# A change to a kernel

A Trainium2 kernel in raw Bass. Each change is traced through the code before it is run; then its result is given, and at the end why.

## The inputs

The reference program's inputs, by name, type and shape:

~~~text
L0_attn_a_x: float32 [8, 256, 128]
L0_attn_a_Wq: float32 [128, 128]
L0_attn_a_Wk: float32 [128, 128]
L0_attn_a_Wv: float32 [128, 128]
L0_attn_a_Wg: float32 [128, 128]
L0_attn_a_Wo: float32 [128, 128]
L0_attn_a_gamma: float32 [128]
L0_attn_a_beta: float32 [128]
L0_attn_b_Wq: float32 [128, 128]
L0_attn_b_Wk: float32 [128, 128]
L0_attn_b_Wv: float32 [128, 128]
L0_attn_b_u: float32 [16, 8]
L0_attn_b_v: float32 [16, 8]
L0_attn_b_Wo: float32 [128, 128]
L0_attn_b_bo: float32 [128]
L0_ffn_w1s: float32 [128, 512]
L0_ffn_w2s: float32 [128, 512]
L0_ffn_w3s: float32 [512, 128]
L0_ffn_W1: float32 [8, 128, 512]
L0_ffn_W2: float32 [8, 128, 512]
L0_ffn_W3: float32 [8, 512, 128]
L0_ffn_Wg: float32 [128, 8]
~~~

## The kernel

This version passes the check below. Parts that the changes do not touch are left out, as marked.

~~~python
from contextlib import ExitStack
import numpy as np
import concourse.bass as bass
from concourse import mybir
ALU = mybir.AluOpType
ACT = mybir.ActivationFunctionType
AX_X = mybir.AxisListType.X
F32 = mybir.dt.float32
BF16 = mybir.dt.bfloat16
U8 = mybir.dt.uint8
U32 = mybir.dt.uint32
I32 = mybir.dt.int32
P = 128
BATCH, SEQ, D = 8, 256, 128
TOK = BATCH * SEQ
NT = TOK // P
QT = SEQ // P
H, DH = 16, 8
# ... lines 19 to 30 left out
SCALE = float(DH) ** -0.5
# ... lines 32 to 35 left out
HG = 4
UPB = QT * (H // HG)
UNITS = BATCH * UPB
BODY = 2 * UPB
# ... lines 40 to 53 left out
class Signal:
    def __init__(self, sem, start=0):
        self.sem, self.start = sem, start
    def item(self, n):
        return n + (self.start + 1)
    def spare(self, n, ring):
        return n + (self.start + 1 - ring)
    def moved(self, n):
        return 16 * n + self.start
def build_program(nc, x_in, weights, spread_w, consts, rows, positions, row96,
                  token_ids, clear_row, w1, w2, w3, w1s, w2s, w3s, out, last_phase=4):
    with ExitStack() as ctx:
        def sb(name, shape, dt=F32):
            return ctx.enter_context(nc.sbuf_tensor(name, shape, dt))
        def signal(name, start=0):
            return Signal(ctx.enter_context(nc.semaphore(name)), start)
        def dram(name, shape, dt=F32):
            return nc.dram_tensor(name, shape, dt, kind="Internal").ap()
        def take_in(eng):
            eng.sem_inc(waits_taken.sem, 1)
        x = sb("x", [P, NT, D])
        xn = sb("xn", [P, NT, ROWW])
        xT = sb("xT", [P, TOK + P])
        W = sb("W", [P, W_ALL])
        C = sb("C", [P, C_ALL])
        w12 = sb("w12", [P, NE + 1, 2 * INTER])
        w3t = sb("w3t", [P, NE + 1, KI, D])
        stats = sb("stats", [P, NT, 6])
        mean_var = sb("mean_var", [P, NT, 2])
        spread = sb("spread", [P, 3, NT])
        cb = sb("cb", [P, 4, P], BF16)
        crow = sb("crow", [P, ROWW])
        one8b = sb("one8b", [P, NT * NE], BF16)
        slotu = sb("slotu", [P, NT], U32)
        slot_ids = sb("slot_ids", [P, SLOT_TILES], U32)
# ... lines 89 to 94 stand in the diff
        msk = sb("msk", [P, 2, HG, P], U8)
        rowb = sb("rowb", [P, 2, D])
        rpos = sb("rpos", [DH, 2, SEQ])
        rpb = sb("rpb", [DH, 3, SEQ], BF16)
        arena = sb("arena", [P, 24700])
        used = [0]
        def cut(*shape, dt=F32):
# ... lines 102 to 113 left out
        wv = cut(DH * P)
# ... lines 115 to 128 left out
        vnext = cut(NT, D)
# ... lines 130 to 138 left out
        osb, otok, t4 = cut(2 * HG, P), cut(2, H, 9), cut(2, D)
# ... lines 140 to 145 left out
        on = xn[:, :, 0:D]
# ... lines 147 to 162 left out
        dve_order = signal("dve_order")
        steps = [0]
# ... lines 165 to 171 left out
        a_qk, a_gate = signal("a_qk", 2), signal("a_gate", 1)
        a_value = signal("a_value")
        a_kv = signal("a_kv", 4)
        a_state = signal("a_state", 4)
        a_read = signal("a_read", 4)
# ... lines 177 to 196 left out
        e_back = per_layer("e_back", 16 * st)
        f_back, f_done = list(zip(*[per_layer(f"back{c}", 16) for c in range(NC)])), per_layer("done", NC)
        b_proj, b_raw = signal("b_proj"), signal("b_raw")
        b_rot, b_rotp = signal("b_rot"), signal("b_rotp")
        b_hi, b_mid = signal("b_hi"), signal("b_mid")
        b_rest, b_restp = signal("b_rest"), signal("b_restp")
        b_low, b_lowp = signal("b_low"), signal("b_lowp")
# ... lines 204 to 210 stand in the diff
        s_exp = signal("s_exp", 8)
        s_turn, s_col = signal("s_turn", 4), signal("s_col", 4)
        s_av, s_avc = signal("s_av", 2), signal("s_avc", 1)
# ... lines 214 to 219 stand in the diff
        N_BATCH = 4 * len(RUNS) + 1
        def rests(c):
            k = c % 2
            return raw[:, k, 0], raw[:, k, 3], rot[:, k, 0], rot[:, k, 2]
        block = ctx.enter_context(nc.Block())
        @block.sync
        def _(sp):
            def load(dst, src, sig):
                sp.dma_start(dst, src).then_inc(sig.sem, 16)
# ... lines 229 to 243 left out
            load(rowb[:, 0], rows[0:1, :].to_broadcast([P, D]), b_here)
            load(rowb[:, 1], rows[1:2, :].to_broadcast([P, D]), b_here)
            load(rpos[:, 0], positions, b_here)
            rows_v = slot_rows.rearrange("(s p) d -> s p d", p=P)
            def clear(f):
                sp.wait_ge(clear_here.sem, clear_here.moved(1))
                load(slot_rows.rearrange("(s p) d -> p s d", p=P),
                     crow[:].rearrange("p (a d) -> p a d", a=1).to_broadcast([P, SLOT_TILES, ROWW]), f_cleared[f])
            clear(0)
            def ffn(f):
# ... lines 254 to 258 left out
                with sp.Fori(1, SLOT_TILES // 4) as i:
                    for k in range(4):
                        sp.wait_ge(e_turn[f].sem, e_turn[f].spare(i * 4 + k, 4))
# ... lines 262 to 274 left out
            if last_phase >= 3:
                sp.wait_ge(b_pos.sem, b_pos.item(3))
                def repeated(part, run):
                    rows, wide = part.shape
# ... lines 279 to 321 left out
                with sp.Fori(1, BATCH // 2) as i:
                    for par in range(2):
                        sp.wait_ge(s_scores.sem, s_scores.spare(i * BODY + ((par + 1) * UPB - 1), BODY))
# ... lines 325 to 336 left out
        def _(pe):
# ... lines 338 to 348 left out
            with pe.Fori(0, NC) as c:
                pe.wait_ge(ln_cols[0].sem, ln_cols[0].item(c))
                for j, w in enumerate((W_Q, W_K, W_G)):
                    if j < 2:
                        pe.wait_ge(a_qk.sem, a_qk.spare(c * 2 + j, 2))
                    else:
                        pe.wait_ge(a_gate.sem, a_gate.spare(c, 1))
# ... lines 356 to 358 left out
            def spread(c, e):
                pe.wait_ge(a_kv.sem, a_kv.spare(c * DH + e, 4))
                nc.tensor.matmul(PS[:, e % 4], wv[:, e * P:(e + 1) * P], xT[:, bass.ts(c, CH)],
                                 start=True, stop=True).then_inc(a_value.sem, 1)
            def summed(c, g):
                pe.wait_ge(a_read.sem, a_read.item(c * DH + 4 * g + 3))
                if g == 0:
                    pe.wait_ge(a_y.sem, a_y.spare(c, 1))
# ... lines 367 to 383 left out
            pe.wait_ge(a_kv.sem, a_kv.item(NC * DH - 1))
# ... lines 385 to 399 left out
            def ffn(f, l):
# ... lines 401 to 407 left out
                def shared_out(c, k):
                    pe.wait_ge(f_hid[f].sem, f_hid[f].item(c * KI + k))
                    if k == 0:
                        pe.wait_ge(f_res[f].sem, f_res[f].spare(c, 1))
# ... lines 412 to 416 left out
                def shared_step(c, k):
                    pe.wait_ge(f_gelu[f].sem, f_gelu[f].spare(c * KI + k, 2))
                    nc.tensor.matmul(PS[:, k % 2], w12[:, NE, k * P:(k + 1) * P], xT[:, bass.ts(c, CH)],
                                     start=True, stop=True).then_inc(f_gate[f].sem, 1)
                    pe.wait_ge(f_hid[f].sem, f_hid[f].spare(c * KI + k, 2))
                    nc.tensor.matmul(PS[:, 2 + k % 2], w12[:, NE, INTER + k * P:INTER + (k + 1) * P],
                                     xT[:, bass.ts(c, CH)], start=True, stop=True).then_inc(f_up[f].sem, 1)
# ... lines 424 to 451 left out
                def gate(s, k, e):
                    pe.wait_ge(e_col[f].sem, e_col[f].item(s))
                    pe.wait_ge(e_gelu[f].sem, e_gelu[f].spare(s, 2))
                    nc.tensor.matmul(PS[:, k % 2], xrT[:, k], w12[:, e, 0:INTER],
                                     start=True, stop=True).then_inc(e_gate[f].sem, 1)
                def up(s, k, e):
                    pe.wait_ge(e_hid[f].sem, e_hid[f].spare(s, 2))
                    nc.tensor.matmul(PS[:, 2 + k % 2], xrT[:, k], w12[:, e, INTER:2 * INTER],
                                     start=True, stop=True).then_inc(e_up[f].sem, 1)
                def turn_hidden(s, k):
                    pe.wait_ge(e_hid[f].sem, e_hid[f].item(s))
                    pe.wait_ge(e_hcol[f].sem, e_hcol[f].spare(s, 2))
# ... lines 464 to 466 left out
                def down(s, k, e):
                    pe.wait_ge(e_hcol[f].sem, e_hcol[f].item(s))
                    pe.wait_ge(e_row[f].sem, e_row[f].spare(s, 1))
# ... lines 470 to 475 left out
                def step(i, k, word, j0, s_min=None):
                    s = i * 4 + k
                    free_run = s_min is None
                    if free_run or s_min + 1 < SLOT_TILES:
                        turn_in(s + 1, (k + 1) % 4)
                    enters = free_run or s_min < SLOT_TILES
                    if enters:
                        gate(s, k % 4, expert_of(word, k - j0))
                    if free_run or s_min >= 2:
                        down(s - 2, (k - 2) % 4, expert_of(word, k - 2 - j0))
                    if enters:
                        up(s, k % 4, expert_of(word, k - j0))
                    if free_run or 1 <= s_min < SLOT_TILES + 1:
                        turn_hidden(s - 1, (k - 1) % 4)
# ... lines 490 to 508 left out
            def attention():
# ... lines 510 to 533 left out
                def scores(i, k, tile_out):
                    u = i * BODY + k
                    k = k % BODY
                    par, qt, hg = k // UPB, (k // HG) % QT, k % HG
# ... lines 538 to 541 left out
                    def all_keys():
                        for a in range(HG):
                            h = HG * hg + a
                            if a % 2 == 0:
                                pe.wait_ge(s_exp.sem, s_exp.spare(u * HG + (a + 1), 2 * HG))
# ... lines 547 to 555 left out
                    def other_side():
                        pe.wait_ge(s_pick.sem, s_pick.spare(u, 1))
                        if tile_out is not None:
                            pe.wait_ge(s_otc.sem, s_otc.item(tile_out))
# ... lines 560 to 578 left out
                def turn(u, k):
                    k = k % BODY
                    for a in range(HG):
                        pe.wait_ge(s_exp.sem, s_exp.item(u * HG + a))
                        if a % 2 == 0:
                            pe.wait_ge(s_col.sem, s_col.spare(u * 2 + a // 2, 2))
# ... lines 585 to 589 left out
                def weigh(i, k):
                    u = i * BODY + k
                    k = k % BODY
                    par, hg = k // UPB, k % HG
# ... lines 594 to 596 left out
                    pe.wait_ge(s_avc.sem, s_avc.spare(u, 1))
# ... lines 598 to 605 left out
                    ins.then_inc(s_av.sem, 1)
                def turn_out(i, k, u_min):
                    pe.wait_ge(s_avc.sem, s_avc.item(i * BODY + (k - 5)))
                    pe.wait_ge(s_otc.sem, s_otc.spare(i * (BODY // HG) + (k - 8) // HG, 1))
                    pe.wait_ge(s_pick.sem, s_pick.item(i * BODY + (k - 1) if u_min is None else min(u_min, UNITS) - 1))
# ... lines 611 to 613 left out
                def step(i, k, u_min=None):
                    u = i * BODY + k
                    free_run = u_min is None
                    turns = k % HG == 0 and (free_run or u_min >= 8)
                    if turns:
                        turn_out(i, k, u_min)
                    if free_run or u_min < UNITS:
                        tile_out = i * (BODY // HG) + (k - 8) // HG if turns else None
                        if k >= BODY:
                            scores(i + 1, k - BODY, tile_out)
                        else:
                            scores(i, k, tile_out)
                    if free_run or 2 <= u_min < UNITS + 2:
                        turn(u - 2, k - 2)
                    if free_run or 3 <= u_min < UNITS + 3:
                        weigh(i, k - 3) if k - 3 < BODY else weigh(i + 1, k - 3 - BODY)
                for k in range(5):
                    step(0, k, k)
                with pe.Fori(0, UNITS // BODY - 1) as i:
                    for k in range(5, BODY + 5):
                        step(i, k)
                last = UNITS // BODY - 1
                for k in range(5, BODY + 5):
                    step(last, k, last * BODY + k)
                for n in range(NT):
                    if n % 4 == 0:
                        pe.wait_ge(t_on.sem, t_on.item(n + 3))
                    ins = nc.tensor.transpose(PS[:, n // 4, (n % 4) * P:(n % 4 + 1) * P], on[:, n], ident)
# ... lines 642 to 646 left out
                    ins = nc.tensor.matmul(PS[:, 4 + n // 4, (n % 4) * P:(n % 4 + 1) * P], onT[:, n * P:(n + 1) * P],
                                           W[:, W_BO:W_BO + D], start=True, stop=True)
                    if n % 4 == 3:
                        ins.then_inc(b_out.sem, 1)
            if last_phase >= 3:
                attention()
            if last_phase >= 4:
# ... lines 654 to 660 stand in the diff
                steps[0] += 1
                return 1
            nc.vector.memset(xT[:, TOK:TOK + P], 0.0).then_inc(pad_set.sem, 1)
            def norm_begin(l, c, src):
                for n in range(4 * c, 4 * c + 4):
                    nc.vector.bn_stats(stats[:, n], src(n)).then_inc(dve_order.sem, step())
                dve.wait_ge(dve_order.sem, steps[0])
# ... lines 668 to 670 left out
            def norm_end(l, c):
                here = slice(4 * c, 4 * c + 4)
                dve.wait_ge(ln_std[l].sem, ln_std[l].item(c))
                nc.vector.reciprocal(spread[:, 1, here], spread[:, 0, here]).then_inc(dve_order.sem, step())
                dve.wait_ge(dve_order.sem, steps[0])
                nc.vector.scalar_tensor_tensor(out=spread[:, 2, here], in0=mean_var[:, here, 0], scalar=-1.0,
                                               in1=spread[:, 1, here], op0=ALU.mult, op1=ALU.mult)\
# ... lines 678 to 688 left out
            with dve.Fori(0, NC) as c:
                for j, dst in enumerate((qT, kT)):
                    dve.wait_ge(a_proj.sem, a_proj.item(c * 3 + j))
                    nc.vector.tensor_scalar(dst[:, bass.ts(c, CH)], PS[:, 4 + j], 1.0, None, ALU.mult).then_inc(a_qk.sem, 1)
# ... lines 693 to 699 left out
            nc.vector.tensor_scalar(msk[:, 0], tri, 0.0, None, ALU.is_equal).then_inc(dve_order.sem, step())
            nc.vector.tensor_scalar(msk[:, 1], tri, 0.0, None, ALU.is_gt).then_inc(dve_order.sem, step())
            dve.wait_ge(a_qk.sem, a_qk.item(2 * NC - 1))
            dve.wait_ge(a_gate.sem, a_gate.item(NC - 1))
            with dve.Fori(0, NC) as c:
                def product(e):
                    n = c * DH + e
                    dve.wait_ge(a_value.sem, a_value.item(n))
                    dve.wait_ge(a_state.sem, a_state.spare(n * 2 + 1, 4))
                    nc.vector.tensor_tensor(kvb[:, e % 2], kT[:, bass.ts(c, CH)], PS[:, e % 4], ALU.mult)\
                        .then_inc(a_kv.sem, 1)
                def state(e):
                    n = c * DH + e
                    dve.wait_ge(a_kv.sem, a_kv.item(n))
                    dve.wait_ge(a_read.sem, a_read.spare(n, 4))
                    for j in range(SPC):
                        nc.vector.tensor_tensor_scan(
                            hb[:, e % 4, j * SEQ:(j + 1) * SEQ], aT[:, bass.ds(c * CH + j * SEQ, SEQ)],
                            kvb[:, e % 2, j * SEQ:(j + 1) * SEQ], 0.0, ALU.mult, ALU.add).then_inc(a_state.sem, 1)
# ... lines 719 to 731 left out
            def add_bank(sig, done, bank0):
                def add(c):
                    dve.wait_ge(sig.sem, sig.item(c))
                    part = x[:, 4 * c:4 * c + 4].rearrange("p a b -> p (a b)")
                    nc.vector.tensor_tensor(part, part, PS[:, bank0 + c], ALU.add).then_inc(done.sem, 1)
                    dve.wait_ge(done.sem, done.item(c))
                return add
            def ffn(f, l, before):
                stream_norm(l, before)
                def hidden_step(c, k):
# ... lines 742 to 744 left out
                    dve.wait_ge(f_out[f].sem, f_out[f].spare(n, 4))
                    nc.vector.tensor_tensor(hT[:, k], gk[:, k % 2], PS[:, 2 + k % 2], ALU.mult)\
                        .then_inc(f_hid[f].sem, 1)
                def add_shared(c):
                    dve.wait_ge(f_out[f].sem, f_out[f].item(c * KI + KI - 1))
                    part = x[:, bass.ds(c * 4, 4)].rearrange("p a b -> p (a b)")
                    nc.vector.tensor_tensor(part, part, PS[:, 4], ALU.add).then_inc(f_res[f].sem, 1)
# ... lines 752 to 758 left out
                for n in range(NT):
                    nc.vector.max(mx8[:, n], logits(n)).then_inc(dve_order.sem, step())
                dve.wait_ge(dve_order.sem, steps[0])
                for n in range(NT):
                    nc.vector.max_index(ix8[:, n], mx8[:, n], logits(n)).then_inc(dve_order.sem, step())
                dve.wait_ge(dve_order.sem, steps[0])
                nc.vector.tensor_copy(ixf, ix8[:, :, 0]).then_inc(dve_order.sem, step())
                dve.wait_ge(dve_order.sem, steps[0])
                iota = C[:, C_IOTA:C_IOTA + NE].rearrange("p (a e) -> p a e", a=1).to_broadcast([P, NT, NE])
                nc.vector.tensor_tensor(one8, iota, ixf.rearrange("p (n a) -> p n a", a=1).to_broadcast([P, NT, NE]),
                                        ALU.is_equal).then_inc(dve_order.sem, step())
                dve.wait_ge(dve_order.sem, steps[0])
# ... lines 771 to 774 left out
                nc.vector.tensor_copy(tot, PS[:, 7, 0:NT * NE].rearrange("p (n e) -> p e n", e=NE))\
                    .then_inc(dve_order.sem, step())
                dve.wait_ge(dve_order.sem, steps[0])
                nc.vector.tensor_tensor_scan(csum.rearrange("p a b -> p (a b)"), C[:, C_ONE:C_ONE + NE * NT],
                                             tot.rearrange("p a b -> p (a b)"), 0.0, ALU.mult, ALU.add)\
                                                 .then_inc(dve_order.sem, step())
                nc.vector.tensor_reduce(cnt8[:, 0], tot, AX_X, ALU.add).then_inc(dve_order.sem, step())
                dve.wait_ge(dve_order.sem, steps[0])
                thr = C[:, C_THR:C_THR + NE * NT].rearrange("p (a b) -> p a b", a=NE)
                nc.vector.tensor_tensor(cmp8, cnt8[:, 0].rearrange("p (e a) -> p e a", a=1).to_broadcast([P, NE, NT]),
                                        thr, ALU.is_gt).then_inc(dve_order.sem, step())
                nc.vector.tensor_tensor(base, csum, tot, ALU.subtract).then_inc(dve_order.sem, step())
                dve.wait_ge(dve_order.sem, steps[0])
                nc.vector.tensor_reduce(cnt8[:, 1], cmp8, AX_X, ALU.add).then_inc(dve_order.sem, step())
                dve.wait_ge(dve_order.sem, steps[0])
                nc.vector.tensor_tensor_scan(cnt8[:, 2], C[:, C_ONE:C_ONE + NE], cnt8[:, 1], 0.0,
                                             ALU.mult, ALU.add).then_inc(dve_order.sem, step())
                dve.wait_ge(dve_order.sem, steps[0])
                nc.vector.tensor_tensor(cnt8[:, 3], cnt8[:, 2], cnt8[:, 1], ALU.subtract)\
                    .then_inc(dve_order.sem, step())
                slot_no = C[:, C_SLOT:C_SLOT + SLOT_TILES * NE].rearrange("p (s e) -> p s e", e=NE)
                nc.vector.tensor_tensor(ecmp, slot_no,
                                        cnt8[:, 2].rearrange("p (a e) -> p a e", a=1).to_broadcast([P, SLOT_TILES, NE]),
                                        ALU.is_ge).then_inc(dve_order.sem, step())
                dve.wait_ge(dve_order.sem, steps[0])
                nc.vector.scalar_tensor_tensor(out=cnt8[:, 4], in0=cnt8[:, 3], scalar=float(P), in1=base[:, :, 0],
                                               op0=ALU.mult, op1=ALU.subtract).then_inc(dve_order.sem, step())
                nc.vector.tensor_reduce(eidf[:, 0], ecmp, AX_X, ALU.add).then_inc(dve_order.sem, step())
                dve.wait_ge(dve_order.sem, steps[0])
                nc.vector.tensor_tensor(cmp8, base, cnt8[:, 4].rearrange("p (e a) -> p e a", a=1).to_broadcast([P, NE, NT]),
                                        ALU.add).then_inc(dve_order.sem, step())
                nc.vector.tensor_scalar(eidf[:, 0], eidf[:, 0], float(NE - 1), None, ALU.min)\
                    .then_inc(dve_order.sem, step())
                dve.wait_ge(dve_order.sem, steps[0])
                nc.vector.tensor_tensor(work, PS[:, 6, 0:NT * NE].rearrange("p (n e) -> p n e", e=NE),
                                        cmp8.rearrange("p e n -> p n e"), ALU.add).then_inc(dve_order.sem, step())
                nc.vector.tensor_copy(eidf[:, 1], eidf[:, 0]).then_inc(dve_order.sem, step())
                dve.wait_ge(dve_order.sem, steps[0])
                nc.vector.tensor_tensor(work, work, one8, ALU.mult).then_inc(dve_order.sem, step())
                for j in range(1, 6):
                    n = SLOT_TILES - j
                    dve.wait_ge(dve_order.sem, steps[0])
                    nc.vector.scalar_tensor_tensor(out=eidf[:, 1, 0:n], in0=eidf[:, 0, j:], scalar=float(NE ** j),
                                                   in1=eidf[:, 1, 0:n], op0=ALU.mult, op1=ALU.add)\
                                                       .then_inc(dve_order.sem, step())
                    if j == 1:
                        nc.vector.tensor_reduce(slotf, work, AX_X, ALU.add).then_inc(dve_order.sem, step())
                    if j == 2:
                        nc.vector.tensor_copy(slotu[:], slotf).then_inc(f_slots[f].sem, 1)
                dve.wait_ge(dve_order.sem, steps[0])
# ... lines 825 to 829 left out
                def columns(s, k):
                    dve.wait_ge(e_turn[f].sem, e_turn[f].item(s))
                    dve.wait_ge(e_up[f].sem, e_up[f].spare(s, 4))
# ... lines 833 to 837 left out
                def product(s, k):
                    dve.wait_ge(e_gelu[f].sem, e_gelu[f].item(s))
                    dve.wait_ge(e_up[f].sem, e_up[f].item(s))
                    dve.wait_ge(e_hturn[f].sem, e_hturn[f].spare(s, 2))
# ... lines 842 to 859 left out
                def finish(c):
# ... lines 861 to 867 left out
                    nc.vector.tensor_tensor(part, part, yback[:, 4 * c:4 * c + 4], ALU.add).then_inc(f_done[f].sem, 1)
# ... lines 869 to 873 left out
            def attention():
# ... lines 875 to 878 left out
                nc.vector.tensor_tensor(rpos[:, 1], rpos[:, 0], rpb[:, 0], ALU.subtract).then_inc(b_pos.sem, 1)
# ... lines 880 to 882 left out
                nc.vector.tensor_tensor(rpb[:, 2], rpos[:, 1], rpb[:, 1], ALU.subtract).then_inc(b_pos.sem, 1)
# ... lines 884 to 892 left out
                for c in range(NC + 1):
                    k = c % 2
                    if c < NC:
# ... lines 896 to 904 left out
                        nc.vector.tensor_tensor(rot[:, k, 0], rot[:, k, 0], rot[:, k, 1], ALU.add).then_inc(b_rot.sem, 1)
                        rest_of(c, 1)
                    if c > 0:
                        for t in range(3):
# ... lines 909 to 911 left out
                            nc.vector.tensor_tensor(pb[:, c - 1, 3 * t + 2], rests(c - 1)[t],
                                                    pb[:, c - 1, 3 * t + 1], ALU.subtract).then_inc(b_low.sem, 1)
# ... lines 914 to 917 left out
                nc.vector.tensor_tensor(x[:], x[:], rowb[:, 1].rearrange("p (a d) -> p a d", a=1).to_broadcast([P, NT, D]),
                                        ALU.add).then_inc(dve_order.sem, step())
# ... lines 920 to 922 left out
                for g in range(NT // 4):
                    b, now = 4 * (g % 2), tq[:, g % 2]
                    dve.wait_ge(b_tok.sem, b_tok.item(g))
                    if g >= 2:
                        dve.wait_ge(b_tsum.sem, b_tsum.item(g - 2))
                    nc.vector.tensor_tensor(now.rearrange("p (n d) -> p n d", n=4),
                                            PS[:, b].rearrange("p (n d) -> p n d", n=4),
                                            rowb[:, 0].rearrange("p (a d) -> p a d", a=1).to_broadcast([P, 4, D]),
                                            ALU.add).then_inc(b_tokd.sem, 1)
                    dve.wait_ge(b_tokd.sem, b_tokd.item(2 * g))
                    nc.vector.tensor_tensor(now, now, PS[:, b + 1], ALU.mult).then_inc(b_tokd.sem, 1)
                    dve.wait_ge(b_tokd.sem, b_tokd.item(2 * g + 1))
                    nc.vector.tensor_reduce(nsd[:, 4 * g:4 * g + 4], now.rearrange("p (n d h) -> p n h d", n=4, h=H),
                                            AX_X, ALU.add).then_inc(b_tsum.sem, 1)
                dve.wait_ge(b_tsum.sem, b_tsum.item(NT // 4 - 1))
# ... lines 938 to 945 stand in the diff
                    qt, hg = (kk // HG) % QT, kk % HG
                    tile = (i if k < BODY else i + 1) * (BODY // HG) + kk // HG
                    main = PS[:, 2 * (k % 2):2 * (k % 2) + 2].rearrange("p a (b j) -> p (a b) j", b=2)
                    dve.wait_ge(s_scores.sem, s_scores.item(u))
                    take_in(dve)
                    nc.vector.copy_predicated(main[:, :, qt * P:(qt + 1) * P], msk[:, qt],
                                              PS[:, 4].rearrange("p (a j) -> p a j", a=HG)).then_inc(s_pick.sem, 1)
                    dve.wait_ge(s_pick.sem, s_pick.item(u))
                    nc.vector.tensor_reduce(mxs[:, k % 2], main, AX_X, ALU.max).then_inc(s_max.sem, 1)
# ... lines 955 to 989 stand in the diff
                    dve.wait_ge(t_on.sem, t_on.spare(tile, 2))
                    nc.vector.tensor_copy(otok[:, ((k - 8) // HG) % 2],
                                          PS[:, 4].rearrange("p (h w) -> p h w", w=VW)[:, :, 0:DH + 1])\
                                              .then_inc(s_otc.sem, 1)
                def tile_arg(i, k):
                    kk = k % BODY
                    par = (kk // HG) % 2
# ... lines 997 to 1004 stand in the diff
                    dve.wait_ge(s_av.sem, s_av.item(i * BODY + k))
                    dve.wait_ge(s_ot.sem, s_ot.spare(i * (BODY // HG) + k // HG, 2))
                    nc.vector.tensor_scalar(osb[:, k % (2 * HG)], PS[:, 7, 0:P], 1.0, None, ALU.mult)\
                        .then_inc(s_avc.sem, 1)
                def dve_unit(i, k, u_min=None):
                    if k % HG == 0 and (u_min is None or u_min >= 8):
                        output_rows(i, k)
                    if u_min is None or u_min < UNITS:
                        pick_and_max(i, k)
                        if k % HG == HG - 1:
                            tile_arg(i, k) if k < BODY else tile_arg(i + 1, k - BODY)
                    if u_min is None or 3 <= u_min < UNITS + 3:
# ... lines 1017 to 1023 stand in the diff
                    for k in range(LAG, BODY + LAG):
                        dve_unit(i, k)
                last = UNITS // BODY - 1
                for k in range(LAG, BODY + LAG):
                    dve_unit(last, k, last * BODY + k)
            if last_phase >= 3:
# ... lines 1030 to 1036 left out
        def _(act):
            for sig in [a_gate, a_y, s_exp, s_col, t_exp] + \
                    [s[0] for s in (f_gelu, e_gelu, e_hcol)]:
                act.sem_inc(sig.sem, sig.start)
# ... lines 1041 to 1070 left out
            with act.Fori(0, NC) as c:
                act.wait_ge(a_sum.sem, a_sum.item(c * 2 + 1))
                nc.scalar.copy(yT[:, bass.ts(c, CH)], PS[:, 4]).then_inc(a_y.sem, 1)
# ... lines 1074 to 1077 left out
            def ffn(f, l):
# ... lines 1079 to 1081 left out
                def shared_gelu(c):
                    for k in range(KI):
                        n = c * KI + k
                        act.wait_ge(f_gate[f].sem, f_gate[f].item(n))
                        act.wait_ge(f_hid[f].sem, f_hid[f].spare(n, 2))
# ... lines 1087 to 1089 left out
                def gelu(s, k):
                    act.wait_ge(e_gate[f].sem, e_gate[f].item(s))
                    act.wait_ge(e_hid[f].sem, e_hid[f].spare(s, 2))
                    nc.scalar.activation(eg[:, k % 2], PS[:, k % 2], ACT.Gelu).then_inc(e_gelu[f].sem, 1)
                def hidden_columns(s, k):
                    act.wait_ge(e_hturn[f].sem, e_hturn[f].item(s))
                    act.wait_ge(e_out[f].sem, e_out[f].spare(s, 2))
# ... lines 1097 to 1109 left out
            def attention():
# ... lines 1111 to 1149 left out
                def exps(u, k):
                    act.wait_ge(s_nmax.sem, s_nmax.item(u))
                    main = PS[:, 2 * (k % 2):2 * (k % 2) + 2].rearrange("p a (b j) -> p (a b) j", b=2)
                    hg = k % HG
                    for a in range(HG):
                        act.wait_ge(s_turn.sem, s_turn.spare(u * 2 + a // 2, 4))
                        h = HG * hg + a
                        nc.scalar.activation(pr[:, k % 2, a], main[:, a], ACT.Exp, scale=SCALE,
                                             bias=nmax[:, (k // HG) % 2, h:h + 1]).then_inc(s_exp.sem, 1)
                def weight_columns(u, k):
                    for a in range(2):
                        act.wait_ge(s_turn.sem, s_turn.item(u * 2 + a))
                        act.wait_ge(s_av.sem, s_av.spare(u, 2))
                        nc.scalar.copy(prT[:, k % 2, 2 * a:2 * a + 2].rearrange("p a t -> p (a t)"), PS[:, 5 + a])\
                            .then_inc(s_col.sem, 1)
                def act_unit(i, k, u_min=None):
                    u = i * BODY + k
                    free_run = u_min is None
                    if free_run or 2 <= u_min < UNITS + 2:
                        weight_columns(u - 2, k - 2)
                    if free_run or u_min < UNITS:
                        exps(u, k)
                    if k % HG == 0 and (free_run or u_min >= HG):
                        tile = i * (BODY // HG) + (k - HG) // HG
                        act.wait_ge(t_arg.sem, t_arg.item(tile))
                        par = ((k - HG) // HG) % 2
                        nc.scalar.activation(esm[:, par, 1], esm[:, par, 0], ACT.Exp).then_inc(t_exp.sem, 1)
                for k in range(4):
                    act_unit(0, k, k)
                with act.Fori(0, UNITS // BODY - 1) as i:
                    for k in range(4, BODY + 4):
                        act_unit(i, k)
                last = UNITS // BODY - 1
                for k in range(4, BODY + 4):
                    act_unit(last, k, last * BODY + k)
                for c in range(NC):
                    act.wait_ge(b_on_turn.sem, b_on_turn.item(c))
                    nc.scalar.copy(onT[:, c * CH:(c + 1) * CH], PS[:, c]).then_inc(b_on_col.sem, 1)
            if last_phase >= 3:
                attention()
            if last_phase >= 4:
# ... lines 1191 to 1197 stand in the diff
            pool.wait_ge(a_qk.sem, a_qk.item(2 * NC - 1))
            with pool.Fori(0, NC) as c:
                for e in range(DH):
                    n = c * DH + e
                    pool.wait_ge(a_state.sem, a_state.item(n * 2 + 1))
                    pool.wait_ge(a_sum.sem, a_sum.spare(c * 2 + e // 4, 2))
                    take_in(pool)
                    nc.gpsimd.tensor_tensor(zb[:, e], qT[:, bass.ts(c, CH)], hb[:, e % 4], ALU.mult)\
                        .then_inc(a_read.sem, 1)
            def ffn(f, l):
# ... lines 1208 to 1210 left out
                for n in range(NT):
                    pool.indirect_dma_start(slot_rows[:, :], bass.IndirectOffsetOnAxis(ap=slotu[:, n:n + 1], axis=0),
                                            xn[:, n], None).then_inc(f_sent[f].sem, 16)
                pool.wait_ge(f_ids[f].sem, f_ids[f].moved(1))
                for s in range(SLOT_TILES):
                    pool.wait_ge(e_row[f].sem, e_row[f].item(s))
                    pool.indirect_dma_start(token_out[:, :], bass.IndirectOffsetOnAxis(ap=slot_ids[:, s:s + 1], axis=0),
# ... lines 1218 to 1221 left out
            def attention():
                def by_seq(ap):
                    return ap.rearrange("p (b t) -> p b t", t=SEQ)
                def table(col):
                    return C[:, col:col + SEQ].rearrange("p (a t) -> p a t", a=1).to_broadcast([P, SPC, SEQ])
                for c in range(NC + 1):
                    k, n = c % 2, 3 * c
                    if c < NC:
# ... lines 1230 to 1232 left out
                        nc.gpsimd.tensor_tensor(by_seq(rot[:, k, 2]), by_seq(raw[:, k, 1]), table(C_COS2), ALU.mult)\
                            .then_inc(b_rotp.sem, 1)
                        nc.gpsimd.tensor_tensor(by_seq(rot[:, k, 3]), by_seq(raw[:, k, 2]), table(C_SIN2), ALU.mult)\
                            .then_inc(b_rotp.sem, 1)
                        pool.wait_ge(b_rotp.sem, b_rotp.item(n + 1))
                        nc.gpsimd.tensor_tensor(rot[:, k, 2], rot[:, k, 2], rot[:, k, 3], ALU.add).then_inc(b_rotp.sem, 1)
                    if c > 0:
                        pool.wait_ge(b_mid.sem, b_mid.item(4 * c - 1))
                        pool.wait_ge(b_restp.sem, b_restp.item(c - 1))
                        nc.gpsimd.tensor_tensor(pb[:, c - 1, 11], rests(c - 1)[3], pb[:, c - 1, 10], ALU.subtract)\
                            .then_inc(b_lowp.sem, 1)
                    if c < NC:
                        pool.wait_ge(b_rotp.sem, b_rotp.item(n + 2))
                        pool.wait_ge(b_hi.sem, b_hi.item(4 * c + 3))
                        nc.gpsimd.tensor_tensor(rot[:, k, 2], rot[:, k, 2], pb[:, c, 9], ALU.subtract)\
# ... lines 1248 to 1250 left out
                nc.gpsimd.memset(vring.rearrange("p a b w -> p (a b w)"), 0.0).then_inc(b_vpad.sem, 1)
                pool.wait_ge(b_vpad.sem, b_vpad.item(0))
                padded = vring.rearrange("p a b (h w) -> p a b h w", w=VW)
                nc.gpsimd.memset(padded.rearrange("p a b h w -> p (a b h) w")[:, :, DH:DH + 1], 1.0).then_inc(b_vpad.sem, 1)
                pool.wait_ge(b_vpad.sem, b_vpad.item(1))
                def pad_values(b, par):
                    for j in range(QT):
# ... lines 1258 to 1272 stand in the diff
                ffn(1, 3)
def host_constants():
    f = np.float32
    p = np.arange(P)
    consts = np.zeros((P, C_ALL), f)
    consts[:, C_ID:C_ID + P] = np.eye(P)
    consts[:, C_EPS] = EPS
    for g in range(2):
        consts[p, C_HEADS + 32 * g + H * g + p // DH] = 1
# ... lines 1282 to 1287 left out
    consts[P - 1, C_LAST:C_LAST + NT] = np.where(np.arange(NT) % QT == QT - 1, -BIG, 0)
    freq = (1.0 / 10000.0 ** (np.arange(0, DH, 2, dtype=f) / f(DH))).astype(f).astype(np.float64)
    pos = np.arange(SEQ)
    half = DH // 2
    dim = p // H
# ... lines 1293 to 1300 left out
    rules = np.zeros((2, H, SEQ), "uint16")
# ... lines 1302 to 1339 left out
~~~

## The check

Each version is built for the chip and then run in the instruction-level simulator with its race detector on. The run must end, and the outputs must be finite and agree with the reference within bounds. A version can fail by a data race, a semaphore race, a deadlock, NaN or inf, wrong values, a read of memory that it has not written, or a refusal by the build. The simulator fills memory that was never written with NaN and refuses most reads of bytes that still belong to an earlier tile.

## Change 1, to the kernel above

~~~diff
--- before.py
+++ after.py
@@ -89,6 +89,7 @@
         idsb = sb("idsb", [P, NT], I32)
         eword = sb("eword", [P, SLOT_TILES], I32)
         nsd = sb("nsd", [P, NT, H])
+        nsd_now = sb("nsd_now", [P, 2, H])
         nmax = sb("nmax", [P, 2, H])
         mxs = sb("mxs", [P, 2, HG])
         esm = sb("esm", [P, 2, 4, H])
@@ -204,7 +205,7 @@
         b_parts = [signal(f"b_parts{c}") for c in range(NC)]
         b_pos, b_pos_out = signal("b_pos"), signal("b_pos_out")
         b_tok, b_tokv, b_tokd = signal("b_tok"), signal("b_tokv"), signal("b_tokd")
-        b_tsum = signal("b_tsum")
+        b_tsum, b_nsd = signal("b_tsum"), signal("b_nsd")
         b_vpad, b_vring = signal("b_vpad"), signal("b_vring")
         b_stack = [signal(f"b_stack{k}") for k in range(2)]
         s_scores, s_pick, s_max, s_nmax = signal("s_scores"), signal("s_pick", 1), signal("s_max"), signal("s_nmax")
@@ -214,6 +215,7 @@
         s_ot, s_otc = signal("s_ot", 2), signal("s_otc", 1)
         t_arg, t_exp, t_den, t_rden = signal("t_arg"), signal("t_exp", 2), signal("t_den"), signal("t_rden")
         t_v, t_sum, t_on = signal("t_v"), signal("t_sum"), signal("t_on", 2)
+        t_nsd = signal("t_nsd")
         b_on_turn, b_on_col, b_out, b_res = signal("b_on_turn"), signal("b_on_col"), signal("b_out"), signal("b_res")
         N_STORE = 3 + len(RUNS)
         N_CONST = 3
@@ -654,7 +656,7 @@
                 ffn(1, 3)
         @block.vector
         def _(dve):
-            for sig in [a_qk, a_kv, a_state, s_pick, t_on, s_otc, s_avc] + \
+            for sig in [a_qk, a_kv, a_state, s_pick, s_otc, s_avc] + \
                     [s[0] for s in (f_res, e_col, e_hid, e_row, f_hid)]:
                 dve.sem_inc(sig.sem, sig.start)
             def step():
@@ -938,8 +940,7 @@
                 last_q = C[:, C_LAST:C_LAST + NT].rearrange("p (n a) -> p n a", a=1).to_broadcast([P, NT, H])
                 nc.vector.tensor_tensor(nsd[:], nsd[:], last_q, ALU.add).then_inc(dve_order.sem, step())
                 dve.wait_ge(dve_order.sem, steps[0])
-                nc.vector.tensor_scalar(nsd[:], nsd[:], -SCALE, None, ALU.mult).then_inc(dve_order.sem, step())
-                dve.wait_ge(dve_order.sem, steps[0])
+                nc.vector.tensor_scalar(nsd[:], nsd[:], -SCALE, None, ALU.mult).then_inc(b_nsd.sem, 1)
                 def pick_and_max(i, k):
                     u = i * BODY + k
                     kk = k % BODY
@@ -955,35 +956,20 @@
                     dve.wait_ge(s_max.sem, s_max.item(u))
                     if hg == 0:
                         dve.wait_ge(t_exp.sem, t_exp.spare(tile, 2))
+                        dve.wait_ge(t_nsd.sem, t_nsd.item(tile))
                     nc.vector.scalar_tensor_tensor(
                         out=nmax[:, (k // HG) % 2, hg * HG:(hg + 1) * HG], in0=mxs[:, k % 2], scalar=-SCALE,
-                        in1=nsd[:, bass.ds(tile, 1), hg * HG:(hg + 1) * HG].rearrange("p a h -> p (a h)"),
+                        in1=nsd_now[:, (k // HG) % 2, hg * HG:(hg + 1) * HG],
                         op0=ALU.mult, op1=ALU.min).then_inc(s_nmax.sem, 1)
-                def finish_tile(i, k):
-                    kk = k % BODY
-                    par = (kk // HG) % 2
-                    tile = i * (BODY // HG) + kk // HG
-                    one = bass.ds(tile, 1)
+                def denominators(i, k):
+                    par = (k % BODY // HG) % 2
+                    tile = i * (BODY // HG) + k % BODY // HG
                     dve.wait_ge(s_otc.sem, s_otc.item(tile))
                     dve.wait_ge(t_exp.sem, t_exp.item(tile))
                     e_next, den, rden = esm[:, par, 1], esm[:, par, 2], esm[:, par, 3]
                     nc.vector.tensor_tensor(den, otok[:, par, :, 8], e_next, ALU.add).then_inc(t_den.sem, 1)
-                    wide = e_next.rearrange("p (h a) -> p h a", a=1).to_broadcast([P, H, DH])
-                    nc.vector.tensor_tensor(t4[:, par].rearrange("p (h d) -> p h d", h=H),
-                                            vnext[:, one].rearrange("p a (h d) -> p (a h) d", h=H), wide, ALU.mult)\
-                        .then_inc(t_v.sem, 1)
                     dve.wait_ge(t_den.sem, t_den.item(tile))
                     nc.vector.reciprocal(rden, den).then_inc(t_rden.sem, 1)
-                    dve.wait_ge(t_v.sem, t_v.item(tile))
-                    nc.vector.tensor_tensor(t4[:, par].rearrange("p (h d) -> p h d", h=H),
-                                            t4[:, par].rearrange("p (h d) -> p h d", h=H),
-                                            otok[:, par, :, 0:DH], ALU.add).then_inc(t_sum.sem, 1)
-                    dve.wait_ge(t_rden.sem, t_rden.item(tile))
-                    dve.wait_ge(t_sum.sem, t_sum.item(tile))
-                    nc.vector.tensor_tensor(on[:, one].rearrange("p a (h d) -> p (a h) d", h=H),
-                                            t4[:, par].rearrange("p (h d) -> p h d", h=H),
-                                            rden.rearrange("p (h a) -> p h a", a=1).to_broadcast([P, H, DH]), ALU.mult)\
-                        .then_inc(t_on.sem, 1)
                 def output_rows(i, k):
                     tile = i * (BODY // HG) + (k - 8) // HG
                     dve.wait_ge(s_ot.sem, s_ot.item(tile))
@@ -997,8 +983,7 @@
                     tile = i * (BODY // HG) + kk // HG
                     dve.wait_ge(s_nmax.sem, s_nmax.item(i * BODY + kk))
                     dve.wait_ge(t_on.sem, t_on.spare(tile, 2))
-                    nc.vector.tensor_tensor(esm[:, par, 0], nmax[:, par],
-                                            nsd[:, bass.ds(tile, 1)].rearrange("p a h -> p (a h)"), ALU.subtract)\
+                    nc.vector.tensor_tensor(esm[:, par, 0], nmax[:, par], nsd_now[:, par], ALU.subtract)\
                         .then_inc(t_arg.sem, 1)
                 LAG = 5
                 def outputs(i, k):
@@ -1017,7 +1002,7 @@
                         outputs(i, k - 3)
                     done = k - LAG
                     if done % HG == HG - 1 and (u_min is None or u_min >= LAG):
-                        finish_tile(i, done)
+                        denominators(i, done)
                 for k in range(LAG):
                     dve_unit(0, k, k)
                 with dve.Fori(0, UNITS // BODY - 1) as i:
@@ -1191,7 +1176,7 @@
                 ffn(1, 3)
         @block.gpsimd
         def _(pool):
-            for sig in [a_read]:
+            for sig in [a_read, t_on]:
                 pool.sem_inc(sig.sem, sig.start)
             for sig in [a_sum, s_av, s_turn, s_ot] + [s[0] for s in (f_out, e_up, e_hturn, e_out)]:
                 pool.sem_inc(sig.sem, sig.start)
@@ -1258,15 +1243,48 @@
                         ins = nc.gpsimd.tensor_copy(padded[:, par, j, :, 0:DH],
                                                     vals[:, bass.ds(b * QT + j, 1)].rearrange("p a (h d) -> p (a h) d", h=H))
                     ins.then_inc(b_vring.sem, 1)
+                def next_scores(tile, par):
+                    nc.gpsimd.tensor_copy(nsd_now[:, par], nsd[:, bass.ds(tile, 1)].rearrange("p a h -> p (a h)"))\
+                        .then_inc(t_nsd.sem, 1)
+                def finish_tile(tile, par):
+                    one = bass.ds(tile, 1)
+                    e_next, rden = esm[:, par, 1], esm[:, par, 3]
+                    now = t4[:, par].rearrange("p (h d) -> p h d", h=H)
+                    pool.wait_ge(t_exp.sem, t_exp.item(tile))
+                    take_in(pool)
+                    nc.gpsimd.tensor_tensor(now, vnext[:, one].rearrange("p a (h d) -> p (a h) d", h=H),
+                                            e_next.rearrange("p (h a) -> p h a", a=1).to_broadcast([P, H, DH]),
+                                            ALU.mult).then_inc(t_v.sem, 1)
+                    pool.wait_ge(s_otc.sem, s_otc.item(tile))
+                    pool.wait_ge(t_v.sem, t_v.item(tile))
+                    nc.gpsimd.tensor_tensor(now, now, otok[:, par, :, 0:DH], ALU.add).then_inc(t_sum.sem, 1)
+                    pool.wait_ge(t_rden.sem, t_rden.item(tile))
+                    pool.wait_ge(t_sum.sem, t_sum.item(tile))
+                    take_in(pool)
+                    nc.gpsimd.tensor_tensor(on[:, one].rearrange("p a (h d) -> p (a h) d", h=H), now,
+                                            rden.rearrange("p (h a) -> p h a", a=1).to_broadcast([P, H, DH]), ALU.mult)\
+                        .then_inc(t_on.sem, 1)
                 for b in range(2):
                     pool.wait_ge(b_tokv.sem, b_tokv.item(2 * (b * QT // 4)))
                     pad_values(b, b)
                 pool.wait_ge(b_tokv.sem, b_tokv.item(2 * (NT // 4) - 1))
-                with pool.Fori(1, BATCH // 2) as i:
-                    for par in range(2):
-                        pool.wait_ge(s_av.sem, s_av.spare(i * BODY + ((par + 1) * UPB - 1), BODY))
-                        take_in(pool)
-                        pad_values(i * 2 + par, par)
+                pool.wait_ge(b_nsd.sem, b_nsd.item(0))
+                for tile in range(2):
+                    next_scores(tile, tile)
+                tiles = BODY // HG
+                with pool.Fori(0, UNITS // BODY - 1) as i:
+                    for j in range(tiles):
+                        finish_tile(i * tiles + j, j % 2)
+                        next_scores(i * tiles + (j + 2), j % 2)
+                        if j % QT == QT - 1:
+                            par = j // QT
+                            pool.wait_ge(s_av.sem, s_av.item(i * BODY + ((par + 1) * UPB - 1)))
+                            take_in(pool)
+                            pad_values(i * 2 + (2 + par), par)
+                for tile in range(NT - tiles, NT):
+                    finish_tile(tile, tile % 2)
+                    if tile + 2 < NT:
+                        next_scores(tile + 2, tile % 2)
             if last_phase >= 3:
                 attention()
             if last_phase >= 4:
~~~

### Trace

1. The hunks in order.
- New SBUF `nsd_now` [P, 2, H] fp32, 128 bytes a partition.
- New signals `b_nsd` (start 0) and `t_nsd` (start 0).
- The start increment of `t_on` (2) leaves VectorE's list.
- The last `nsd` scaling now increments `b_nsd`; its `dve_order` wait goes.
- `pick_and_max` waits on `t_nsd` at `hg == 0` and reads `nsd_now`. `finish_tile` on VectorE shrinks to `denominators` (`den`, `rden`).
- `tile_arg` reads `nsd_now[:, par]`.
- `dve_unit` calls `denominators`.
- GpSimd takes the start increment of `t_on`.
- GpSimd gains `next_scores` and `finish_tile` (`t4`, `vnext`, `esm`, `otok`, `on`) and a new loop around `pad_values`.

2. Numbers. QT = 2, UPB = 8, UNITS = 64, BODY = 16, NT = 16, `tiles` = 4. Tile T holds units 4T..4T+3, par = T % 2. `item(n)` = n + start + 1. GpSimd's `Fori(0, 3)` finishes tiles 0..11, copies `nsd` tiles 2..13 and pads batches 2..7, as the old `Fori(1, 4)` did. The tail finishes 12..15 and copies 14, 15. `t_nsd` reaches 16 = `item(15)`; `t_on` reaches 2 + 16 = 18 = `item(15)`.

3. Operand legality. The new GpSimd operands are `nsd`, `nsd_now`, `esm`, `xn` (through `on`) and the arena cuts `t4`, `vnext`, `otok`: all SBUF, fp32, none in PSUM. `bass.ds(tile, 1)` gets a GpSimd register value in the loop, at most 13, within NT = 16.

4. Start value of `t_on`. GpSimd adds 2 at its block's start. Could a wait pass or block differently? The lowest waits are `t_on.spare(0, 2)` = 1 and `spare(1, 2)` = 2, in attention. All increments of `t_on` now come from GpSimd, and the start increment is first in its stream, so each value has a single source.

5. First writes of `nsd_now`. `pool.wait_ge(b_nsd.sem, b_nsd.item(0))` orders the copies after the scaling. Two `next_scores` fill slots 0 and 1, `t_nsd` = 2. VectorE at tile 0 waits `t_nsd` ≥ 1, at tile 1 ≥ 2. The reads at hg = 1..3 and in `tile_arg` follow that wait on the same queue. VectorE no longer reads `nsd` after the scaling in the printed lines, so the removed `dve_order` wait guarded nothing else; `steps[0]` loses one step and one increment together.

6. Overwrite of `nsd_now`. `next_scores(T + 2)` writes slot T % 2. Are tile T's readers done? `finish_tile(T)` first waits `t_exp.item(T)`; that Exp waited `t_arg.item(T)`, the completion of `tile_arg(T)`, which reads the slot. `tile_arg` itself waited `s_nmax.item(4T + 3)`, covering all four `scalar_tensor_tensor` reads. The chain holds through completion semaphores. `t_nsd` increments come from one engine, and value T + 3 is posted only after tile T is finished.

7. The `esm` ring.
- `esm[:, par, 1]` is written by ScalarE's Exp of tile T + 2 and now read by GpSimd for tile T. The Exp waits `t_arg.item(T + 2)`; `tile_arg` waits `t_on.spare(T + 2, 2)` = T + 3 = `t_on.item(T)`. That last GpSimd multiply waited `t_sum`, which waited `t_v`, the reader of `e_next`.
- `rden` is written by `denominators(T + 2)` after `t_exp.item(T + 2)`, which sits behind the same `t_on.item(T)` wait. GpSimd's read of `rden` for T is the instruction that posts it.
- GpSimd reads `rden` after `t_rden.item(tile)`.

8. `otok` and `t4`. `output_rows(T)` waits `t_on.spare(tile, 2)`, so GpSimd's add of tile T − 2 is complete before the slot is rewritten. GpSimd reads it after `s_otc.item(tile)` = T + 2. `t4[:, par]` is rewritten by the multiply of T + 2; its last reader is the `on` write of T, the same engine, yet the wait `t_exp.item(T + 2)` also carries `t_on.item(T)` by step 7. Read-after-write inside `finish_tile` is covered by `t_v` and `t_sum`.

9. Who orders `vnext` for GpSimd? Its writers are left out. GpSimd waits `b_tokv.item(7)` before the loop, and `t_exp`, `s_otc` and `t_rden` carry VectorE's earlier waits. The first multiply has `t_exp.item(T)` behind `tile_arg(T)` on VectorE, which is after every wait VectorE made before its unit loop; the old reader ran only five units later, with no `vnext` wait in the removed block. The same holds for earlier users of `xn`, under `on`, and of `t4`'s arena bytes: the removed waits were `t_v`, `t_rden`, `t_sum`, all moved across.

10. Deadlock through `t_nsd`? VectorE unit 4(T + 2) waits for `next_scores(T + 2)`, behind `finish_tile(T)`, which needs `t_rden.item(T)`. `denominators` runs when `(k - 5) % 4 == 3`, so k = 8, 12, ...: done = 4T + 3 at unit 4T + 8. That is the same unit as `pick_and_max` of tile T + 2, since 4(T + 2) = 4T + 8.

11. Order inside that unit, for T = 0, k = 8. `dve_unit` runs `output_rows(0, 8)` for tile 0, then `pick_and_max(0, 8)`: kk = 8, hg = 0, tile = 2. It executes `dve.wait_ge(t_nsd.sem, t_nsd.item(tile))`, value 3. Only afterwards come `outputs` and `denominators(i, done)` with done = 3, tile 0, at the end of `dve_unit`.

12. GpSimd at that moment. `t_nsd` = 2 from step 5. The third increment is `next_scores(2, 0)`, after `finish_tile(0, 0)`. In that function `t_exp.item(0)` is met, `s_otc.item(0)` = 2 is met by `output_rows` at k = 8, then `pool.wait_ge(t_rden.sem, t_rden.item(tile))` needs `t_rden` ≥ 1. The only increment is the `reciprocal` in `denominators`. Did an earlier unit run it? For k = 0..4, done % 4 == 3 gives k = 0 (done = −5) and k = 4 (done = −1), both refused by `u_min >= LAG`. For k = 5, 6, 7, done = 0, 1, 2. So `t_rden` is 0.

13. The cycle. VectorE at unit 8 waits `t_nsd` ≥ 3; GpSimd posts it only after passing `t_rden` ≥ 1; VectorE posts that only later in unit 8, behind its own wait in one in-order stream. No other engine increments either semaphore. The old code had no such wait, since `nsd` was read whole.

14. `pad_values`. The wait `s_av.item(i * 16 + 7)` at par 0 equals the old `spare((i + 1) * 16 + 7, 16)`: both are i·16 + 10. The guard is unchanged in value, and it lies past the blocked point.

15. Weighing. Steps 3 to 9 found no unordered access among units 0..8, and the new semaphores have single sources. The cycle of step 13 is certain on every schedule and is met at the third tile of attention, with TensorE and ScalarE then stalling on `s_nmax` and its followers. The forecast is a deadlock.

Verdict before the run: it deadlocks (chance of passing: 2 in 100).

### Result

The version deadlocked.

~~~text
DeadlockException: Deadlock detected!
simulate(): machine quiescent with 38 timeline(s) still parked — deadlock:
  Core 0: DVE waits for PL, PL waits for DVE.
  The program has branches, so an instruction said to be still to come may never run.
  Core 0: DVE is stuck at I-4966 (TensorScalarPtr, kernel.py:960): t_nsd (Sem239) is 2 and must be >= 3. PL I-7366 (TensorCopy, kernel
~~~

## Trying a fix

Step 13 found it: DVE's `t_nsd`, 2 against 3, is the unit-8 wait for `next_scores(2, 0)`, likely the message's PL `TensorCopy`. The refill needs only `t_exp.item(T)` (step 6), so it belongs before `finish_tile`, ahead of the `t_rden` wait; two slots then suffice.

~~~diff
--- before.py
+++ after.py
@@ -1251,6 +1251,4 @@
                     e_next, rden = esm[:, par, 1], esm[:, par, 3]
                     now = t4[:, par].rearrange("p (h d) -> p h d", h=H)
-                    pool.wait_ge(t_exp.sem, t_exp.item(tile))
-                    take_in(pool)
                     nc.gpsimd.tensor_tensor(now, vnext[:, one].rearrange("p a (h d) -> p (a h) d", h=H),
                                             e_next.rearrange("p (h a) -> p h a", a=1).to_broadcast([P, H, DH]),
@@ -1275,6 +1273,8 @@
                 with pool.Fori(0, UNITS // BODY - 1) as i:
                     for j in range(tiles):
+                        pool.wait_ge(t_exp.sem, t_exp.item(i * tiles + j))
+                        take_in(pool)
+                        next_scores(i * tiles + (j + 2), j % 2)
                         finish_tile(i * tiles + j, j % 2)
-                        next_scores(i * tiles + (j + 2), j % 2)
                         if j % QT == QT - 1:
                             par = j // QT
@@ -1283,7 +1283,9 @@
                             pad_values(i * 2 + (2 + par), par)
                 for tile in range(NT - tiles, NT):
-                    finish_tile(tile, tile % 2)
+                    pool.wait_ge(t_exp.sem, t_exp.item(tile))
+                    take_in(pool)
                     if tile + 2 < NT:
                         next_scores(tile + 2, tile % 2)
+                    finish_tile(tile, tile % 2)
             if last_phase >= 3:
                 attention()
~~~

The refill for tile T + 2 now needs `t_exp` of T and GpSimd's completion of T − 1, whose `t_rden` comes in unit 4T + 4, before unit 4T + 8. `tile_arg(T)` still precedes the overwrite. Counts stay 16 and no space is added. The pads wait on units 7 and 15 without holding a refill they need. The remaining risk is a race or another fault beyond unit 8 that the deadlock hid. Chance of passing: 84 in 100.

The patched version passed the check.

The run confirms that the cycle is gone and that no second fault lay behind it in the simulator; the patched version was not run on a chip. The patch cures the fault: all work that the change moved stays on GpSimd, and the operations of `finish_tile` now queue behind the copy. The wait for `t_exp.item(T)` is enough for the refill but is not the least that would do: `t_arg.item(T)` already follows the slot's readers. The tail hunk was not tested alone. Calling `denominators` between `output_rows` and `pick_and_max` would also break the cycle; that was not run.

## Why change 1 failed

VectorE and GpSimd run nothing that follows an unmet `wait_ge` in their own streams; the Trainium skill's "PSUM — Partial Sum Buffer" calls their queues strict FIFO. Before the change VectorE read `nsd` whole and did its own finishing, so `pick_and_max` waited for nothing that GpSimd had to post after `denominators`.

A chip would hang too (not run): the waits are unsatisfiable on any schedule, the first cause of hangs that the Trainium skill's "Debugging Trainium Hangs" lists.

The trace in hindsight. Steps 10 to 13 decided it, and they hold.

Step 9 rested on left-out lines, the writers of `vnext` and the earlier users of `xn` and the arena. The deadlock stopped the first run before most of steps 6 to 9 were exercised. The patched version keeps the three operations of `finish_tile` and moves its `t_exp` wait to just ahead of `next_scores`, so the chain of step 6 guards the overwrite directly. The simulator's race detector accepts that order and those of steps 7 to 9; that settles nothing about the chip. The trace named no second fault, and the passing run showed none.

To carry over. When work moves from one engine's software-pipelined loop to another engine and a new wait comes back, find the first trip on which the wait exceeds the prologue's increments, and check that whatever the producer needs from the consumer before its increment, directly or through another engine, is issued earlier than that wait in the consumer's stream. Check the later trips and the tail in the same way.
